# First version of a hand-synchronised two-layer LSTM kernel with softmax-free attention, pipelined FFN and residuals

A Trainium2 kernel in raw Bass, reviewed for correctness before it was run.

## The reference

~~~python
import numpy as np
import jax
import jax.numpy as jnp
def _softmax(x, axis=-1):
    return jax.nn.softmax(x, axis=axis)
def _gelu(x):
    return jax.nn.gelu(x, approximate=True)
def _silu(x):
    return jax.nn.silu(x)
def _sigmoid(x):
    return jax.nn.sigmoid(x)
def _layernorm(x, axis=-1, eps=1e-05):
    m = jnp.mean(x, axis=axis, keepdims=True)
    v = jnp.var(x, axis=axis, keepdims=True)
    return (x - m) / jnp.sqrt(v + eps)
def _scatter_add(tgt, idx, src, axis=0):
    return tgt.at[idx].add(src)
def _segment_sum(src, seg, n):
    return jax.ops.segment_sum(src, seg, n)
kernel_name = 'mk_adaln_attn_ffn_d1_seqx_r8_466056'
def setup_inputs(seed: int=0):
    np.random.seed(seed)
    _w = jnp.asarray
    def _rec_inputs():
        import jax
        import jax.numpy as jnp
        _rk = jax.random.key(seed)
        x = -0.0003929 + 0.9999 * jax.random.normal(jax.random.fold_in(_rk, 1), (16, 128, 128), jnp.float32)
        _lenS = 128 - jax.random.randint(jax.random.fold_in(_rk, 7), (16,), 0, max(1, 128 // 4) + 1, jnp.int32)
        _lenS2 = 128 - jax.random.randint(jax.random.fold_in(_rk, 8), (16,), 0, max(1, 128 // 4) + 1, jnp.int32)
        cond_1024 = 0.00513981 + 1.0024 * jax.random.normal(jax.random.fold_in(_rk, 11), (16, 128), jnp.float32)
        return (x, cond_1024)
    x, cond_1024 = _rec_inputs()
    def _L0_cond_setup():
        import jax, jax.numpy as jnp
        import numpy as np
        D = 128
        H = 128
        key = jax.random.key(seed)
        k1, k2, k3, k4 = jax.random.split(key, 4)
        x = jax.random.normal(k1, (32, 64, D), dtype=jnp.float32)
        h0 = jax.random.normal(k2, (32, H), dtype=jnp.float32)
        Wx = jax.random.normal(k3, (D, 4 * H), dtype=jnp.float32) / jnp.sqrt(float(D))
        Wh = jax.random.normal(k4, (H, 4 * H), dtype=jnp.float32) / jnp.sqrt(float(H))
        b = jnp.zeros((4 * H,), dtype=jnp.float32)
        return {'x': x, 'h0': h0, 'Wx': Wx, 'Wh': Wh, 'b': b}
    _L0_cond_all = _L0_cond_setup()
    _L0_cond_in = {k: v for k, v in _L0_cond_all.items() if k in ('Wx', 'Wh', 'b')}
    del _L0_cond_all
    def _L0_attn_setup():
        import jax, jax.numpy as jnp
        import numpy as np
        import math
        IN_DIM = 128
        LATENT_DIM = 32
        OUT_DIM = 128
        def _kaiming(key, fan_out, fan_in):
            std = math.sqrt(2.0 / fan_in)
            return jax.random.normal(key, (fan_out, fan_in), dtype=jnp.float32) * std
        key = jax.random.key(seed)
        kx, kt, kp, kg = jax.random.split(key, 4)
        x = jax.random.normal(kx, (8, 512, IN_DIM), dtype=jnp.float32)
        W_theta = _kaiming(kt, LATENT_DIM, IN_DIM)
        W_phi = _kaiming(kp, LATENT_DIM, IN_DIM)
        W_g = _kaiming(kg, OUT_DIM, IN_DIM)
        return {'x': x, 'W_theta': W_theta, 'W_phi': W_phi, 'W_g': W_g}
    _L0_attn_all = _L0_attn_setup()
    _L0_attn_in = {k: v for k, v in _L0_attn_all.items() if k in ('W_theta', 'W_phi', 'W_g')}
    del _L0_attn_all
    def _L0_cond2_setup():
        import jax, jax.numpy as jnp
        import numpy as np
        import math
        N, T, D, H = (64, 64, 128, 128)
        key = jax.random.key(seed)
        k1, k2, k3, k4 = jax.random.split(key, 4)
        x = jax.random.normal(k1, (N, T, D), dtype=jnp.float32)
        h0 = jax.random.normal(k2, (N, H), dtype=jnp.float32)
        Wx = jax.random.normal(k3, (D, 4 * H), dtype=jnp.float32) / math.sqrt(D)
        Wh = jax.random.normal(k4, (H, 4 * H), dtype=jnp.float32) / math.sqrt(H)
        b = jnp.zeros((4 * H,), dtype=jnp.float32)
        return {'x': x, 'h0': h0, 'Wx': Wx, 'Wh': Wh, 'b': b}
    _L0_cond2_all = _L0_cond2_setup()
    _L0_cond2_in = {k: v for k, v in _L0_cond2_all.items() if k in ('Wx', 'Wh', 'b')}
    del _L0_cond2_all
    def _L0_ffn_setup():
        import jax, jax.numpy as jnp
        import numpy as np
        HIDDEN = 128
        INTER = 512
        key = jax.random.key(seed)
        k1, k2, k3, k4, k5 = jax.random.split(key, 5)
        hidden_states = jax.random.normal(k1, (4, 256, HIDDEN), dtype=jnp.float32)
        W1 = jax.random.normal(k2, (HIDDEN, INTER), dtype=jnp.float32) * (1.0 / np.sqrt(HIDDEN))
        b1 = jax.random.normal(k3, (INTER,), dtype=jnp.float32) * 0.02
        W2 = jax.random.normal(k4, (INTER, HIDDEN), dtype=jnp.float32) * (1.0 / np.sqrt(INTER))
        b2 = jax.random.normal(k5, (HIDDEN,), dtype=jnp.float32) * 0.02
        return {'hidden_states': hidden_states, 'W1': W1, 'b1': b1, 'W2': W2, 'b2': b2}
    _L0_ffn_all = _L0_ffn_setup()
    _L0_ffn_in = {k: v for k, v in _L0_ffn_all.items() if k in ('W1', 'b1', 'W2', 'b2')}
    del _L0_ffn_all
    return {'x': x, 'cond_1024': cond_1024, 'L0_cond_Wx': _L0_cond_in['Wx'], 'L0_cond_Wh': _L0_cond_in['Wh'], 'L0_cond_b': _L0_cond_in['b'], 'L0_attn_W_theta': _L0_attn_in['W_theta'], 'L0_attn_W_phi': _L0_attn_in['W_phi'], 'L0_attn_W_g': _L0_attn_in['W_g'], 'L0_cond2_Wx': _L0_cond2_in['Wx'], 'L0_cond2_Wh': _L0_cond2_in['Wh'], 'L0_cond2_b': _L0_cond2_in['b'], 'L0_ffn_W1': _L0_ffn_in['W1'], 'L0_ffn_b1': _L0_ffn_in['b1'], 'L0_ffn_W2': _L0_ffn_in['W2'], 'L0_ffn_b2': _L0_ffn_in['b2']}
def reference(x, cond_1024, L0_cond_Wx, L0_cond_Wh, L0_cond_b, L0_attn_W_theta, L0_attn_W_phi, L0_attn_W_g, L0_cond2_Wx, L0_cond2_Wh, L0_cond2_b, L0_ffn_W1, L0_ffn_b1, L0_ffn_W2, L0_ffn_b2):
    import jax
    import jax.numpy as jnp
    def _L0_cond_ref(x, h0, Wx, Wh, b):
        import jax, jax.numpy as jnp
        import numpy as np
        D = 128
        H = 128
        Hdim = h0.shape[1]
        x_proj = jnp.einsum('ntd,df->ntf', x, Wx) + b
        def step(carry, xp_t):
            prev_h, prev_c = carry
            h_bar = xp_t + prev_h @ Wh
            i = jax.nn.sigmoid(h_bar[:, 0:Hdim])
            f = jax.nn.sigmoid(h_bar[:, Hdim:2 * Hdim])
            o = jax.nn.sigmoid(h_bar[:, 2 * Hdim:3 * Hdim])
            g = jnp.tanh(h_bar[:, 3 * Hdim:4 * Hdim])
            next_c = f * prev_c + i * g
            next_h = o * jnp.tanh(next_c)
            return ((next_h, next_c), next_h)
        c0 = jnp.zeros_like(h0)
        xs = jnp.swapaxes(x_proj, 0, 1)
        _, hs = jax.lax.scan(step, (h0, c0), xs)
        return jnp.swapaxes(hs, 0, 1)
    def _L0_attn_ref(x, W_theta, W_phi, W_g):
        import jax, jax.numpy as jnp
        import numpy as np
        import math
        IN_DIM = 128
        LATENT_DIM = 32
        OUT_DIM = 128
        def _kaiming(key, fan_out, fan_in):
            std = math.sqrt(2.0 / fan_in)
            return jax.random.normal(key, (fan_out, fan_in), dtype=jnp.float32) * std
        theta_x = jnp.einsum('bnf,lf->bnl', x, W_theta)
        phi_x = jnp.einsum('bnf,lf->bnl', x, W_phi)
        fun_g_x = jnp.einsum('bnf,of->bno', x, W_g)
        scale = 1.0 / math.sqrt(IN_DIM)
        att = jnp.einsum('bnl,bml->bnm', theta_x, phi_x) * scale
        return jnp.einsum('bnm,bmo->bno', att, fun_g_x)
    def _L0_cond2_ref(x, h0, Wx, Wh, b):
        import jax, jax.numpy as jnp
        import numpy as np
        import math
        N, T, D, H = (64, 64, 128, 128)
        Hdim = h0.shape[1]
        c0 = jnp.zeros_like(h0)
        xW = jnp.einsum('ntd,dk->tnk', x, Wx) + b
        def step(carry, xw_t):
            prev_h, prev_c = carry
            a = xw_t + prev_h @ Wh
            i = jax.nn.sigmoid(a[:, :Hdim])
            f = jax.nn.sigmoid(a[:, Hdim:2 * Hdim])
            o = jax.nn.sigmoid(a[:, 2 * Hdim:3 * Hdim])
            g = jnp.tanh(a[:, 3 * Hdim:])
            next_c = f * prev_c + i * g
            next_h = o * jnp.tanh(next_c)
            return ((next_h, next_c), next_h)
        _, hs = jax.lax.scan(step, (h0, c0), xW)
        return jnp.transpose(hs, (1, 0, 2))
    def _L0_ffn_ref(hidden_states, W1, b1, W2, b2):
        import jax, jax.numpy as jnp
        import numpy as np
        HIDDEN = 128
        INTER = 512
        h = jax.nn.relu(jnp.einsum('bsh,hi->bsi', hidden_states, W1) + b1)
        return jnp.einsum('bsi,ih->bsh', h, W2) + b2
    x = x + _L0_attn_ref(_L0_cond_ref(x, cond_1024, L0_cond_Wx, L0_cond_Wh, L0_cond_b), L0_attn_W_theta, L0_attn_W_phi, L0_attn_W_g)
    x = x + _L0_ffn_ref(_L0_cond2_ref(x, cond_1024, L0_cond2_Wx, L0_cond2_Wh, L0_cond2_b), L0_ffn_W1, L0_ffn_b1, L0_ffn_W2, L0_ffn_b2)
    return x
_drawn_inputs = setup_inputs
def setup_inputs(seed=0):
    import zlib
    import numpy as np
    out = dict(_drawn_inputs(seed))
    spreads = {'L0_cond_b': (0.0, 0.1), 'L0_cond2_b': (0.0, 0.294)}
    factors = {'L0_ffn_b1': 4.233, 'L0_ffn_b2': 2.885}
    for name, (base, spread) in spreads.items():
        noise = np.random.default_rng([zlib.crc32(name.encode()), seed]).standard_normal(out[name].shape)
        drawn = base * np.exp(spread * noise) if base else spread * noise
        out[name] = jnp.asarray(drawn.astype(out[name].dtype))
    for name, factor in factors.items():
        out[name] = (out[name] * factor).astype(out[name].dtype)
    return out
~~~

## The kernel

A first version; none has passed the check yet.

The kernel keeps the hidden state transposed and runs both 128-step LSTMs as recurrent loops, with input projections for the next eight-step chunk filling spare TensorE time. Sigmoids become tanh through pre-scaled weights, with h and c held at twice their value. Attention has no softmax, so it is reassociated into small per-batch products. The FFN, residual and output store of the previous chunk run inside the second LSTM's loop, and explicit semaphores order all engines and DMAs.

~~~python
import math
from contextlib import ExitStack
import concourse.bass as bass
from concourse import mybir
def build(nc, x, cond, l1_wx, l1_wh, l1_b, w_theta, w_phi, w_g,
          l2_wx, l2_wh, l2_b, f_w1, f_b1, f_w2, f_b2, out):
    f32 = mybir.dt.float32
    ALU = mybir.AluOpType
    ACT = mybir.ActivationFunctionType
    NB, T, D = x.shape
    H = D
    LAT = w_theta.shape[0]
    P = 128
    CH = P // NB
    NCH = T // CH
    ITER = NCH // 2
    STEPS = 2 * CH
    NJ = f_w1.shape[1] // P
    FILL = 2
    GI, GF, GO, GG = range(4)
    FIG = [GG, GF, GI]
    SC_OUT = 1.0 / math.sqrt(D) / 8.0
    ctx = ExitStack()
    with ctx:
        def sb(name, shape, dt=f32):
            return ctx.enter_context(nc.sbuf_tensor(name, shape, dt))
        def ps(name):
            return ctx.enter_context(nc.psum_tensor(name, [P, 512], f32))
        def sem(name):
            return ctx.enter_context(nc.semaphore(name))
        x_rows = sb("x_rows", [P, NCH, D])
        xT = sb("xT", [P, NCH + 1, P])
        x2T = sb("x2T", [P, NCH + 1, P])
        ident = sb("ident", [P, P])
        ones = sb("ones", [P, P])
        wx = [sb(f"wx{n}", [P, 4 * H]) for n in (1, 2)]
        wh = [sb(f"wh{n}", [P, 4 * H]) for n in (1, 2)]
        bias = [sb(f"bias{n}", [P, 4 * H]) for n in (1, 2)]
        cond_rows = sb("cond_rows", [NB, H])
        h0 = sb("h0", [P, NB])
        wtp = sb("wtp", [P, 2, D])
        wg_rows = sb("wg_rows", [P, D])
        proj = sb("proj", [P, 2, D])
        w1 = sb("w1", [P, NJ * P])
        w2 = sb("w2", [P, NJ, D])
        b1 = sb("b1", [P, NJ])
        b2 = sb("b2", [P, D])
        gates = sb("gates", [P, 2, 4 * NB])
        ogate = sb("ogate", [P, NB])
        prods = sb("prods", [P, 2 * NB])
        tanhc = sb("tanhc", [P, NB])
        ring = sb("ring", [P, STEPS, NB])
        hist = sb("hist", [P, NCH, P])
        hpg = sb("hpg", [P, 2, 2, 2 * D])
        pb = sb("pb", [P, NB, D])
        xin = sb("xin", [P, 2, P])
        xres = sb("xres", [P, 2, P])
        relu = sb("relu", [P, NJ, P])
        y_sb = sb("y_sb", [P, 2, D])
        fig = [ps("fig0"), ps("fig1")]
        ob = [ps("ob0"), ps("ob1")]
        bankU, bankV, bankY, bankW = ps("bankU"), ps("bankV"), ps("bankY"), ps("bankW")
        s_id = sem("s_id")
        s_w1l = sem("s_w1l")
        s_w2l = sem("s_w2l")
        s_x0 = sem("s_x0")
        s_xr = sem("s_xr")
        s_setA = sem("s_setA")
        s_setB = sem("s_setB")
        s_scale = sem("s_scale")
        s_tr = sem("s_tr")
        s_trc = sem("s_trc")
        fig_ready = [sem("fig_ready1"), sem("fig_ready2")]
        o_ready = [sem("o_ready1"), sem("o_ready2")]
        gates_done = [sem("gates_done1"), sem("gates_done2")]
        tanh_done = [sem("tanh_done1"), sem("tanh_done2")]
        prod_done = [sem("prod_done1"), sem("prod_done2")]
        c_ready = [sem("c_ready1"), sem("c_ready2")]
        h_ready = [sem("h_ready1"), sem("h_ready2")]
        hist_saved = sem("hist_saved")
        a_mm1 = sem("a_mm1")
        a_cp1 = sem("a_cp1")
        a_mm2 = sem("a_mm2")
        a_cp2 = sem("a_cp2")
        a_mm3 = sem("a_mm3")
        x2_done = sem("x2_done")
        xin_loaded = sem("xin_loaded")
        xres_loaded = sem("xres_loaded")
        xp_done = sem("xp_done")
        u_ready = sem("u_ready")
        relu_done = sem("relu_done")
        y_ready = sem("y_ready")
        y_copied = sem("y_copied")
        y_stored = sem("y_stored")
        block = ctx.enter_context(nc.Block())
        def gate_cols(g):
            return slice(g * H, (g + 1) * H)
        x_tb = x.rearrange("b (c t) d -> t b c d", t=CH)
        out_tb = out.rearrange("b (c t) d -> c t b d", t=CH)
        @block.sync
        def _(sp):
            sp.dma_start(cond_rows[:], cond).then_inc(s_x0, 16)
            for t in range(CH):
                sp.dma_start(x_rows[NB * t:NB * t + NB, :, :], x_tb[t]).then_inc(s_xr, 16)
            with sp.Fori(0, ITER) as i:
                for half in range(2):
                    sp.wait_ge(h_ready[0], i * STEPS + (CH * (half + 1) + 1))
                    sp.dma_start(hist[:, bass.ds(i * 2 + half, 1), :],
                                 ring[:, CH * half:CH * half + CH, :].rearrange("p t b -> p (t b)").unsqueeze(1)
                                 ).then_inc(hist_saved, 16)
            sp.wait_ge(x2_done, NB)
            sp.dma_start(xin[:, 0, :], x2T[:, 0, :]).then_inc(xin_loaded, 16)
            def bring(i, half):
                c = i * 2 + half
                sp.wait_ge(y_ready, c)
                sp.dma_start(xres[:, half:half + 1, :], x2T[:, bass.ds(c, 1), :]).then_inc(xres_loaded, 16)
                sp.wait_ge(xp_done, c)
                sp.dma_start(xin[:, 1 - half:2 - half, :], x2T[:, bass.ds(c + 1, 1), :]).then_inc(xin_loaded, 16)
            def store(c, slot, count):
                sp.wait_ge(y_copied, count)
                sp.dma_start(out_tb[c], y_sb[:, slot, :]).then_inc(y_stored, 16)
            bring(0, 0)
            bring(0, 1)
            store(0, 0, 2)
            with sp.Fori(1, ITER) as i:
                bring(i, 0)
                c1 = sp.snap(i * 2 - 1)
                sp.wait_ge(y_copied, c1 + 2)
                sp.dma_start(out_tb[bass.ds(c1, 1)].rearrange("o t b d -> (o t) b d"), y_sb[:, 1, :]).then_inc(y_stored, 16)
                bring(i, 1)
                c2 = sp.snap(i * 2)
                sp.wait_ge(y_copied, c2 + 2)
                sp.dma_start(out_tb[bass.ds(c2, 1)].rearrange("o t b d -> (o t) b d"), y_sb[:, 0, :]).then_inc(y_stored, 16)
            store(NCH - 1, 1, NCH + 1)
            sp.wait_ge(y_stored, 16 * NCH)
        @block.gpsimd
        def _(pool):
            nc.gpsimd.memset(ident[:], 0.0).then_inc(s_id, 1)
            pool.wait_ge(s_id, 1)
            nc.gpsimd.affine_select(out=ident[:], in_=ident[:], compare_op=ALU.not_equal, fill=1.0, base=0,
                                    pattern=[[-1, P]], channel_multiplier=1).then_inc(s_id, 1)
            nc.gpsimd.memset(bias[1][:], 0.0).then_inc(s_setA, 1)
            nc.gpsimd.memset(wtp[:], 0.0).then_inc(s_setA, 1)
            pool.wait_ge(s_setA, 2)
            pool.dma_start(bias[1][0:1, :], l2_b.unsqueeze(0)).then_inc(s_w2l, 16)
            pool.dma_start(wtp[0:LAT, 0, :], w_theta).then_inc(s_w2l, 16)
            pool.dma_start(wtp[0:LAT, 1, :], w_phi).then_inc(s_w2l, 16)
            pool.dma_start(wg_rows[:], w_g).then_inc(s_w2l, 16)
            pool.dma_start(wx[1][:], l2_wx).then_inc(s_w2l, 16)
            pool.dma_start(wh[1][:], l2_wh).then_inc(s_w2l, 16)
            pool.dma_start(w1[:], f_w1).then_inc(s_w2l, 16)
            pool.dma_start(w2[:], f_w2.rearrange("(j p) d -> p j d", p=P)).then_inc(s_w2l, 16)
            pool.dma_start(b1[:], f_b1.rearrange("(j p) -> p j", p=P), allow_slow_non_contiguous=True).then_inc(s_w2l, 16)
            pool.dma_start(b2[:], f_b2.unsqueeze(0).broadcast_to([P, D])).then_inc(s_w2l, 16)
            nc.gpsimd.memset(xT[:, NCH, :], 0.0).then_inc(s_setB, 1)
            nc.gpsimd.memset(x2T[:, NCH, :], 0.0).then_inc(s_setB, 1)
            nc.gpsimd.memset(xres[:, 1, :], 0.0).then_inc(s_setB, 1)
            pool.wait_ge(s_w2l, 160)
            for n, src in enumerate((wx[1], wh[1], bias[1])):
                by = 0.5 if n == 1 else 1.0
                nc.gpsimd.tensor_scalar(src[:, 0:3 * H], src[:, 0:3 * H], 0.5 * by, None, ALU.mult).then_inc(s_setB, 1)
                if n == 1:
                    nc.gpsimd.tensor_scalar(src[:, 3 * H:], src[:, 3 * H:], by, None, ALU.mult).then_inc(s_setB, 1)
            nc.gpsimd.tensor_scalar(w1[:], w1[:], 0.5, None, ALU.mult).then_inc(s_setB, 1)
        SETB = 3 + 5
        @block.tensor
        def _(pe):
            def project_gate(layer, p, g, rhs):
                if g == GO:
                    dst = ob[p][:, 0:P]
                    first = True
                else:
                    k = FIG.index(g)
                    dst = fig[p][:, 0:3 * P].rearrange("p (t g b) -> p t g b", g=3, b=NB)[:, :, k, :]
                    first = k == 0
                r = rhs.rearrange("p (t b) -> p t b", b=NB) if g != GO else rhs
                o = ones[:, :].rearrange("p (t b) -> p t b", b=NB) if g != GO else ones[:, :]
                nc.tensor.matmul(dst, wx[layer][:, gate_cols(g)], r, start=first, stop=False, skip_group_check=True)
                return nc.tensor.matmul(dst, bias[layer][:, gate_cols(g)], o, start=False, stop=False,
                                        skip_group_check=True)
            def step(layer, s, count):
                p, t = s // CH, s % CH
                prev = ring[:, (s - 1) % STEPS, :]
                pe.wait_ge(h_ready[layer], count)
                for k, g in enumerate(FIG):
                    c0 = (3 * t + k) * NB
                    last = nc.tensor.matmul(fig[p][:, c0:c0 + NB], wh[layer][:, gate_cols(g)], prev,
                                            start=False, stop=True, skip_group_check=True)
                last.then_inc(fig_ready[layer], 1)
                nc.tensor.matmul(ob[p][:, NB * t:NB * t + NB], wh[layer][:, gate_cols(GO)], prev,
                                 start=False, stop=True, skip_group_check=True).then_inc(o_ready[layer], 1)
            pe.wait_ge(s_id, 2)
            pe.wait_ge(s_x0, 16)
            nc.tensor.transpose(bankW[:, 0:NB], cond_rows[:], ident[0:NB, 0:NB]).then_inc(s_tr, 1)
            pe.wait_ge(s_xr, 16 * CH)
            for q in range(NCH // 4):
                bank = (bankU, bankV)[q % 2]
                if q >= 2:
                    pe.wait_ge(s_trc, q)
                for c in range(4):
                    last = nc.tensor.transpose(bank[:, c * P:c * P + P], x_rows[:, 4 * q + c, :], ident[:])
                last.then_inc(s_tr, 1)
            pe.wait_ge(s_trc, 2)
            pe.wait_ge(s_scale, 6)
            for g in FIG + [GO]:
                project_gate(0, 0, g, xT[:, 0, :])
            pe.wait_ge(s_trc, 1 + NCH // 4)
            pe.wait_ge(s_setB, 1)
            with pe.Fori(0, ITER) as i:
                for s in range(STEPS):
                    p, t = s // CH, s % CH
                    step(0, s, i * STEPS + (s + 1))
                    if t < 4:
                        g = (FIG + [GO])[t]
                        rhs = xT[:, bass.ds(i * 2 + (p + 1), 1), :].rearrange("p c n -> p (c n)")
                        project_gate(0, 1 - p, g, rhs)
                    else:
                        for _ in range(FILL):
                            nc.tensor.matmul(bankW[:, 0:P], ones[:], ident[:], start=True, stop=True)
            pe.wait_ge(s_w2l, 160)
            nc.tensor.matmul(bankU[:, 0:P], wtp[:, 1, :], wtp[:, 0, :], start=True, stop=True).then_inc(s_tr, 1)
            nc.tensor.transpose(bankV[:, 0:P], wg_rows[:], ident[:]).then_inc(s_tr, 1)
            pe.wait_ge(s_trc, 3 + NCH // 4)
            pe.wait_ge(hist_saved, 16 * NCH)
            hist_b = hist[:].rearrange("p c (t b) -> p b (c t)", b=NB)
            mm1 = [bankU, bankV]
            for pair in range(NB // 2):
                if pair >= 2:
                    pe.wait_ge(a_cp1, pair - 1)
                for k in range(2):
                    last = nc.tensor.matmul(mm1[pair % 2][:, 256 * k:256 * k + 256], hist_b[:, 2 * pair + k, :],
                                            proj[:].rearrange("p a n -> p (a n)"), start=True, stop=True)
                last.then_inc(a_mm1, 1)
                if pair >= 1:
                    q = pair - 1
                    pe.wait_ge(a_cp1, q + 1)
                    if q >= 2:
                        pe.wait_ge(a_cp2, q - 1)
                    for k in range(2):
                        last = nc.tensor.matmul((bankY, bankW)[q % 2][:, P * k:P * k + P], hpg[:, q % 2, k, 0:D],
                                                hpg[:, q % 2, k, D:2 * D], start=True, stop=True)
                    last.then_inc(a_mm2, 1)
            q = NB // 2 - 1
            pe.wait_ge(a_cp1, q + 1)
            pe.wait_ge(a_cp2, q - 1)
            for k in range(2):
                last = nc.tensor.matmul((bankY, bankW)[q % 2][:, P * k:P * k + P], hpg[:, q % 2, k, 0:D],
                                        hpg[:, q % 2, k, D:2 * D], start=True, stop=True)
            last.then_inc(a_mm2, 1)
            for b in range(NB):
                pe.wait_ge(a_cp2, b // 2 + 1)
                if b >= 2:
                    pe.wait_ge(x2_done, b - 1)
                nc.tensor.matmul((bankU, bankV)[b % 2][:, 0:P], pb[:, b, :], hist_b[:, b, :],
                                 start=True, stop=True).then_inc(a_mm3, 1)
            pe.wait_ge(s_setB, SETB)
            pe.wait_ge(xin_loaded, 16)
            for g in FIG + [GO]:
                last = project_gate(1, 0, g, xin[:, 0, :])
            last.then_inc(xp_done, 1)
            def ffn_up(half, j):
                return nc.tensor.matmul((bankU, bankV)[j // 2][:, P * (j % 2):P * (j % 2) + P],
                                        w1[:, j * P:j * P + P],
                                        ring[:, CH * half:CH * half + CH, :].rearrange("p t b -> p (t b)"),
                                        start=True, stop=True)
            def ffn_down(j):
                return nc.tensor.matmul(bankY[:, 0:D], relu[:, j, :], w2[:, j, :], start=False, stop=(j == NJ - 1))
            def residual(half):
                return nc.tensor.matmul(bankY[:, 0:D], xres[:, half, :], ident[:], start=True, stop=False)
            with pe.Fori(0, ITER) as i:
                for s in range(STEPS):
                    p, t = s // CH, s % CH
                    step(1, s, i * STEPS + (s + 1))
                    c = i * 2 + p
                    if t == 0:
                        for j in range(2):
                            last = ffn_up(1 - p, j)
                        last.then_inc(u_ready, 1)
                    if t == 1:
                        for j in range(2, 4):
                            last = ffn_up(1 - p, j)
                        last.then_inc(u_ready, 1)
                    if t == 2:
                        pe.wait_ge(xres_loaded, c * 16)
                        pe.wait_ge(y_copied, c)
                        residual(1 - p)
                    if t == 3:
                        pe.wait_ge(relu_done, c * 4 + 2)
                        ffn_down(0)
                        ffn_down(1)
                    if t == 4:
                        pe.wait_ge(relu_done, c * 4 + 4)
                        ffn_down(2)
                        ffn_down(3).then_inc(y_ready, 1)
                    if t == 5:
                        pe.wait_ge(xin_loaded, c * 16 + 32)
                        project_gate(1, 1 - p, FIG[0], xin[:, 1 - p, :])
                    if t == 6:
                        project_gate(1, 1 - p, FIG[1], xin[:, 1 - p, :])
                    if t == 7:
                        project_gate(1, 1 - p, FIG[2], xin[:, 1 - p, :])
                        project_gate(1, 1 - p, GO, xin[:, 1 - p, :]).then_inc(xp_done, 1)
            pe.wait_ge(h_ready[1], T + 1)
            for j in range(4):
                last = ffn_up(1, j)
                if j % 2:
                    last.then_inc(u_ready, 1)
            pe.wait_ge(xres_loaded, 16 * NCH)
            pe.wait_ge(y_copied, NCH)
            residual(1)
            for j in range(4):
                if j % 2 == 0:
                    pe.wait_ge(relu_done, 4 * NCH + 2 + j)
                last = ffn_down(j)
            last.then_inc(y_ready, 1)
        @block.scalar
        def _(act):
            act.dma_start(wx[0][:], l1_wx).then_inc(s_w1l, 16)
            act.dma_start(wh[0][:], l1_wh).then_inc(s_w1l, 16)
            act.wait_ge(s_scale, 1)
            act.dma_start(bias[0][0:1, :], l1_b.unsqueeze(0)).then_inc(s_w1l, 16)
            act.wait_ge(s_id, 2)
            nc.scalar.activation(tanhc[:, 0:1], ident[:, 0:1], ACT.Tanh).then_inc(s_setA, 1)
            act.wait_ge(s_tr, 1)
            nc.scalar.mul(h0[:], bankW[:, 0:NB], 2.0).then_inc(s_trc, 1)
            def step(layer, s, n):
                p, t = s // CH, s % CH
                n1 = n + 1
                act.wait_ge(fig_ready[layer], n1)
                nc.scalar.activation(gates[:, s % 2, NB:4 * NB], fig[p][:, 3 * NB * t:3 * NB * (t + 1)],
                                     ACT.Tanh).then_inc(gates_done[layer], 1)
                act.wait_ge(o_ready[layer], n1)
                nc.scalar.activation(ogate[:], ob[p][:, NB * t:NB * t + NB], ACT.Tanh).then_inc(tanh_done[layer], 1)
                act.wait_ge(c_ready[layer], n1)
                nc.scalar.activation(tanhc[:], gates[:, (s + 1) % 2, 0:NB], ACT.Tanh,
                                     scale=0.5).then_inc(tanh_done[layer], 1)
            with act.Fori(0, ITER) as i:
                for s in range(STEPS):
                    step(0, s, i * STEPS + s)
            act.wait_ge(s_tr, 2 + NCH // 4)
            nc.scalar.mul(proj[:, 0, :], bankU[:, 0:P], SC_OUT).then_inc(s_trc, 1)
            act.wait_ge(s_tr, 3 + NCH // 4)
            nc.scalar.copy(proj[:, 1, :], bankV[:, 0:P]).then_inc(s_trc, 1)
            for pair in range(NB // 2):
                act.wait_ge(a_mm1, pair + 1)
                if pair >= 2:
                    act.wait_ge(a_mm2, pair - 1)
                nc.scalar.copy(hpg[:, pair % 2, :, :].rearrange("p a n -> p (a n)"),
                               (bankU, bankV)[pair % 2][:, :]).then_inc(a_cp1, 1)
            with act.Fori(0, ITER) as i:
                for s in range(STEPS):
                    step(1, s, i * STEPS + s)
        @block.vector
        def _(dve):
            nc.vector.memset(bias[0][:], 0.0).then_inc(s_scale, 1)
            nc.vector.memset(ones[:], 1.0).then_inc(s_scale, 1)
            nc.vector.memset(gates[:, 0, 0:NB], 0.0)
            dve.wait_ge(s_w1l, 48)
            for n, src in enumerate((wx[0], wh[0], bias[0])):
                by = 0.5 if n == 1 else 1.0
                nc.vector.tensor_scalar(src[:, 0:3 * H], src[:, 0:3 * H], 0.5 * by, None, ALU.mult).then_inc(s_scale, 1)
                if n == 1:
                    nc.vector.tensor_scalar(src[:, 3 * H:], src[:, 3 * H:], by, None, ALU.mult).then_inc(s_scale, 1)
            dve.wait_ge(s_trc, 1)
            nc.vector.tensor_copy(ring[:, STEPS - 1, :], h0[:]).then_inc(h_ready[0], 1)
            for q in range(NCH // 4):
                dve.wait_ge(s_tr, 2 + q)
                nc.vector.tensor_copy(xT[:, 4 * q:4 * q + 4, :].rearrange("p c n -> p (c n)"),
                                      (bankU, bankV)[q % 2][:, :]).then_inc(s_trc, 1)
            def step(layer, s, n, extra_wait=None):
                p = s % 2
                n1 = n + 1
                dve.wait_ge(gates_done[layer], n1)
                nc.vector.scalar_tensor_tensor(out=prods[:], in0=gates[:, p, 2 * NB:4 * NB], scalar=1.0,
                                               in1=gates[:, p, 0:2 * NB], op0=ALU.add,
                                               op1=ALU.mult).then_inc(prod_done[layer], 1)
                dve.wait_ge(prod_done[layer], n1)
                nc.vector.scalar_tensor_tensor(out=gates[:, 1 - p, 0:NB], in0=prods[:, 0:NB], scalar=0.5,
                                               in1=prods[:, NB:2 * NB], op0=ALU.mult,
                                               op1=ALU.add).then_inc(c_ready[layer], 1)
                if extra_wait:
                    dve.wait_ge(*extra_wait)
                dve.wait_ge(tanh_done[layer], n * 2 + 2)
                nc.vector.scalar_tensor_tensor(out=ring[:, s, :], in0=ogate[:], scalar=1.0, in1=tanhc[:],
                                               op0=ALU.add, op1=ALU.mult).then_inc(h_ready[layer], 1)
            with dve.Fori(0, ITER) as i:
                for s in range(STEPS):
                    step(0, s, i * STEPS + s, (hist_saved, i * 32 ) if s % CH == 0 else None)
            dve.wait_ge(hist_saved, 16 * NCH)
            nc.vector.tensor_copy(ring[:, STEPS - 1, :], h0[:]).then_inc(h_ready[1], 1)
            nc.vector.memset(gates[:, 0, 0:NB], 0.0)
            for pair in range(NB // 2):
                dve.wait_ge(a_mm2, pair + 1)
                nc.vector.tensor_copy(pb[:, 2 * pair:2 * pair + 2, :].rearrange("p a n -> p (a n)"),
                                      (bankY, bankW)[pair % 2][:, 0:2 * P]).then_inc(a_cp2, 1)
            xb = xT[:, 0:NCH, :].rearrange("p c (t b) -> p b (c t)", b=NB)
            x2b = x2T[:, 0:NCH, :].rearrange("p c (t b) -> p b (c t)", b=NB)
            for b in range(NB):
                dve.wait_ge(a_mm3, b + 1)
                nc.vector.tensor_tensor(out=x2b[:, b, :], in0=(bankU, bankV)[b % 2][:, 0:P], in1=xb[:, b, :],
                                        op=ALU.add).then_inc(x2_done, 1)
            dve.wait_ge(s_setB, SETB)
            def relu_block(j):
                nc.vector.tensor_scalar(relu[:, j, :], (bankU, bankV)[j // 2][:, P * (j % 2):P * (j % 2) + P],
                                        b1[:, j:j + 1], 0.0, ALU.add, ALU.max).then_inc(relu_done, 1)
            with dve.Fori(0, ITER) as i:
                for s in range(STEPS):
                    p, t = s // CH, s % CH
                    step(1, s, i * STEPS + s)
                    c = i * 2 + p
                    if t == 0:
                        dve.wait_ge(u_ready, c * 2 + 1)
                        relu_block(0)
                    if t == 1:
                        relu_block(1)
                        dve.wait_ge(u_ready, c * 2 + 2)
                        relu_block(2)
                    if t == 2:
                        relu_block(3)
                    if t == 5:
                        dve.wait_ge(y_ready, c + 1)
                        nc.vector.tensor_tensor(out=y_sb[:, 1 - p, :], in0=bankY[:, 0:D], in1=b2[:],
                                                op=ALU.add).then_inc(y_copied, 1)
            for j in range(4):
                if j % 2 == 0:
                    dve.wait_ge(u_ready, 2 * NCH + 1 + j // 2)
                relu_block(j)
            dve.wait_ge(y_ready, NCH + 1)
            nc.vector.tensor_tensor(out=y_sb[:, 1, :], in0=bankY[:, 0:D], in1=b2[:], op=ALU.add).then_inc(y_copied, 1)
_INS = ['x', 'cond_1024', 'L0_cond_Wx', 'L0_cond_Wh', 'L0_cond_b', 'L0_attn_W_theta', 'L0_attn_W_phi', 'L0_attn_W_g',
        'L0_cond2_Wx', 'L0_cond2_Wh', 'L0_cond2_b', 'L0_ffn_W1', 'L0_ffn_b1', 'L0_ffn_W2', 'L0_ffn_b2']
def kernel(**inputs):
    import numpy as _np
    import concourse.bacc as _bacc
    from concourse import mybir as _mybir
    from concourse.bass_utils import run_bass_kernel_spmd as _run
    nc = _bacc.Bacc("TRN2", target_bir_lowering=False, num_devices=1)
    arrays, args = {}, []
    for name in _INS:
        a = _np.ascontiguousarray(inputs[name])
        arrays[f"in_{name}_dram"] = a
        args.append(nc.dram_tensor(f"in_{name}_dram", a.shape, _mybir.dt.from_np(a.dtype), kind="ExternalInput").ap())
    x = inputs['x']
    out = nc.dram_tensor("out_0_dram", tuple(x.shape), _mybir.dt.float32, kind="ExternalOutput").ap()
    build(nc, *args, out)
    r = _run(nc, [arrays], core_ids=[0])
    return r.results[0]["out_0_dram"]
~~~

## The check

The check is the build for the chip, then a run in the instruction-level simulator with its race detector on. The run must end, and the outputs must be finite and agree with the reference within bounds. The ways it can end:

A. it passes
B. a data race: two accesses to the same memory (SBUF, PSUM or DRAM) that nothing orders, a PSUM bank conflict among them
C. a semaphore race: a wait that different increments can meet, or an increment or clear that is not ordered with a wait and can change what the wait sees
D. deadlock or hang: instructions wait on each other for ever, whether the build finds the cycle, the simulator stops, or the run times out
E. NaN or inf turns up in an output or on the way
F. wrong values: finite, but they differ from the reference by more than the check allows
G. a read of memory that was never written or still holds another tile's data, or an access out of bounds
H. the build refuses the kernel: no space, an operand or instruction that the hardware rules do not allow, or a check of the builder such as low-precision accumulation
I. the chip stops the program with an error

## The review, before the run

**Arithmetic, safe.**
- `prods` and the 0.5 factor give 2c, `scale=0.5` undoes it, and `ring` holds 2h.
- `wh` carries the extra 0.5, `w1` carries 0.5, and `SC_OUT` divides by 8 for three factors of 2h.
- `proj` = WpᵀWt, then `pb`, then `mm3` reproduces the attention in transposed layout.
- The `(c t)` views merge to step 16.

**PSUM, safe.**
- Eight one-bank tensors fill PSUM exactly.
- In `fig`, only k == 0 has `start=True`. The other gates find their bits clear, overwrite, then accumulate bias and recurrence.
- PE refills `fig[1-p]` only after `h_ready`, which implies ACT finished reading it.
- `bankU`/`bankV` reuse is covered by `s_trc`, `a_cp1`, `x2_done` and the `h_ready` chain. `bankY` reuse is covered by `a_cp2` in attention and by `y_copied` from one FFN chunk to the next.

**Counts, safe.**
- `s_scale` reaches 2+4 = 6, `s_setB` 3+5 = 8, `s_w2l` 10×16 = 160.
- `s_tr` and `s_trc` both end at 7. ACT and DVE both increment `s_trc`, but DVE first waits for ACT's 1, so that order is fixed.
- `tanh_done` gains 2 per step against `n * 2 + 2`.
- `hist_saved` at `i * 32` is the sum of every transfer issued so far when s = 0.
- `xres_loaded` ends at 256, `y_ready` and `y_copied` at 17. Tracing SP's bring/store order against phases 0 to 3 finds no cycle.

**Uninitialised reads, safe.** Chunk NCH of `xT` and `x2T` is zeroed, as are `xres[:, 1]` and c. The chunk −1 FFN result is finite and never stored.

**Doubtful: `s_setA`.** Pool issues `memset(bias[1])` and `memset(wtp)`, each `.then_inc(s_setA, 1)`, then `pool.wait_ge(s_setA, 2)`, then DMAs rows into both tensors. ACT's table warm-up `activation(tanhc[:, 0:1], ident[:, 0:1], ACT.Tanh).then_inc(s_setA, 1)` increments the same semaphore.

ACT is released by `s_id >= 2`, which Pool's `affine_select` raises just before those memsets. Nothing places ACT's increment after Pool's wait. There are therefore three increments against a wait for two. The value 2 can mean bias plus wtp, or bias plus ACT.

In the second case the `wtp[0:LAT, ...]` DMAs are issued while the `wtp` memset may still be writing those bytes. Program order does not help, since a DMA is not held for an engine instruction's completion. This is an ambiguous wait at the start of the run, and it may also surface as a write-write race on `wtp`.

**Doubtful: shared DMA semaphores in layer two.** PE in phase 0 at t == 5 waits `xin_loaded >= 32`, meaning the initial load plus chunk 1. SP's `bring(0, 1)` needs only `y_ready >= 1` (PE at t == 4) and `xp_done >= 1`. It may therefore issue chunk 2 on the same semaphore before chunk 1 is known to have landed. `xres_loaded` has the same shape: chunk 1's load can be in flight when phase 1 waits for 16. The Trainium skill's DMA page says an overlapping DMA's increments can fill such a count.

**Doubtful: `y_sb` reuse.** DVE writes `y_sb[:, 1 - p, :]` every second phase, but `y_stored` is waited on only at the end. Phase 3 rewrites slot 0 after chunk 0's store. The only link is that a later `xres` or `xin` DMA on the same queue completed. If queue order is not accepted as ordering, this is a data race, but it comes much later than `s_setA`.

**Builder risk.** The stores pair a DRAM pattern [8, 16, 128] with an SBUF pattern [128, 128]. Element counts match, shapes do not.

The place that deserves least trust is `s_setA`: two engines increment it without order, and the threshold is below the total.

A 5%, B 30%, C 48%, D 3%, E 1%, F 2%, G 2%, H 8%, I 1%

Forecast: C

## The result

The version failed with a semaphore race.

~~~text
SemaphoreRace: Activation (I-721) increments semaphore 105:s_setA from 2 to 3 and is not ordered after Pool (I-172)'s wait for it >= 2, which can be met by Pool (I-169) (incremented it to 1), Pool (I-170) (incremented it to 2) and also by Pool (I-169) (incremented it to 1) and this update: on hardware the wait may pass after either.
~~~

## The repair

A later version passed the same check. Against the failing version:

~~~diff
--- before.py
+++ after.py
@@ -69,7 +69,9 @@
         s_setB = sem("s_setB")
         s_scale = sem("s_scale")
         s_tr = sem("s_tr")
-        s_trc = sem("s_trc")
+        quad_done = sem("quad_done")
+        h0_done = sem("h0_done")
+        proj_done = sem("proj_done")
         fig_ready = [sem("fig_ready1"), sem("fig_ready2")]
         o_ready = [sem("o_ready1"), sem("o_ready2")]
         gates_done = [sem("gates_done1"), sem("gates_done2")]
@@ -77,21 +79,21 @@
         prod_done = [sem("prod_done1"), sem("prod_done2")]
         c_ready = [sem("c_ready1"), sem("c_ready2")]
         h_ready = [sem("h_ready1"), sem("h_ready2")]
-        hist_saved = sem("hist_saved")
+        hist_saved = [sem("hist_saved0"), sem("hist_saved1")]
         a_mm1 = sem("a_mm1")
         a_cp1 = sem("a_cp1")
         a_mm2 = sem("a_mm2")
         a_cp2 = sem("a_cp2")
         a_mm3 = sem("a_mm3")
         x2_done = sem("x2_done")
-        xin_loaded = sem("xin_loaded")
-        xres_loaded = sem("xres_loaded")
+        xin_loaded = [sem("xin_loaded0"), sem("xin_loaded1")]
+        xres_loaded = [sem("xres_loaded0"), sem("xres_loaded1")]
         xp_done = sem("xp_done")
         u_ready = sem("u_ready")
         relu_done = sem("relu_done")
         y_ready = sem("y_ready")
         y_copied = sem("y_copied")
-        y_stored = sem("y_stored")
+        y_stored = [sem("y_stored0"), sem("y_stored1")]
         block = ctx.enter_context(nc.Block())
         def gate_cols(g):
             return slice(g * H, (g + 1) * H)
@@ -107,18 +109,21 @@
                     sp.wait_ge(h_ready[0], i * STEPS + (CH * (half + 1) + 1))
                     sp.dma_start(hist[:, bass.ds(i * 2 + half, 1), :],
                                  ring[:, CH * half:CH * half + CH, :].rearrange("p t b -> p (t b)").unsqueeze(1)
-                                 ).then_inc(hist_saved, 16)
+                                 ).then_inc(hist_saved[half], 16)
             sp.wait_ge(x2_done, NB)
-            sp.dma_start(xin[:, 0, :], x2T[:, 0, :]).then_inc(xin_loaded, 16)
+            sp.dma_start(xin[:, 0, :], x2T[:, 0, :]).then_inc(xin_loaded[0], 16)
+            sp.wait_ge(s_setB, 2)
+            sp.dma_start(xres[:, 1, :], x2T[:, NCH, :]).then_inc(xres_loaded[1], 16)
+            sp.sem_inc(y_stored[1], 16)
             def bring(i, half):
                 c = i * 2 + half
                 sp.wait_ge(y_ready, c)
-                sp.dma_start(xres[:, half:half + 1, :], x2T[:, bass.ds(c, 1), :]).then_inc(xres_loaded, 16)
+                sp.dma_start(xres[:, half:half + 1, :], x2T[:, bass.ds(c, 1), :]).then_inc(xres_loaded[half], 16)
                 sp.wait_ge(xp_done, c)
-                sp.dma_start(xin[:, 1 - half:2 - half, :], x2T[:, bass.ds(c + 1, 1), :]).then_inc(xin_loaded, 16)
+                sp.dma_start(xin[:, 1 - half:2 - half, :], x2T[:, bass.ds(c + 1, 1), :]).then_inc(xin_loaded[1 - half], 16)
             def store(c, slot, count):
                 sp.wait_ge(y_copied, count)
-                sp.dma_start(out_tb[c], y_sb[:, slot, :]).then_inc(y_stored, 16)
+                sp.dma_start(out_tb[c], y_sb[:, slot, :]).then_inc(y_stored[slot], 16)
             bring(0, 0)
             bring(0, 1)
             store(0, 0, 2)
@@ -126,13 +131,14 @@
                 bring(i, 0)
                 c1 = sp.snap(i * 2 - 1)
                 sp.wait_ge(y_copied, c1 + 2)
-                sp.dma_start(out_tb[bass.ds(c1, 1)].rearrange("o t b d -> (o t) b d"), y_sb[:, 1, :]).then_inc(y_stored, 16)
+                sp.dma_start(out_tb[bass.ds(c1, 1)].rearrange("o t b d -> (o t) b d"), y_sb[:, 1, :]).then_inc(y_stored[1], 16)
                 bring(i, 1)
                 c2 = sp.snap(i * 2)
                 sp.wait_ge(y_copied, c2 + 2)
-                sp.dma_start(out_tb[bass.ds(c2, 1)].rearrange("o t b d -> (o t) b d"), y_sb[:, 0, :]).then_inc(y_stored, 16)
+                sp.dma_start(out_tb[bass.ds(c2, 1)].rearrange("o t b d -> (o t) b d"), y_sb[:, 0, :]).then_inc(y_stored[0], 16)
             store(NCH - 1, 1, NCH + 1)
-            sp.wait_ge(y_stored, 16 * NCH)
+            for slot in range(2):
+                sp.wait_ge(y_stored[slot], 16 * (NCH // 2 + slot))
         @block.gpsimd
         def _(pool):
             nc.gpsimd.memset(ident[:], 0.0).then_inc(s_id, 1)
@@ -154,7 +160,6 @@
             pool.dma_start(b2[:], f_b2.unsqueeze(0).broadcast_to([P, D])).then_inc(s_w2l, 16)
             nc.gpsimd.memset(xT[:, NCH, :], 0.0).then_inc(s_setB, 1)
             nc.gpsimd.memset(x2T[:, NCH, :], 0.0).then_inc(s_setB, 1)
-            nc.gpsimd.memset(xres[:, 1, :], 0.0).then_inc(s_setB, 1)
             pool.wait_ge(s_w2l, 160)
             for n, src in enumerate((wx[1], wh[1], bias[1])):
                 by = 0.5 if n == 1 else 1.0
@@ -162,7 +167,7 @@
                 if n == 1:
                     nc.gpsimd.tensor_scalar(src[:, 3 * H:], src[:, 3 * H:], by, None, ALU.mult).then_inc(s_setB, 1)
             nc.gpsimd.tensor_scalar(w1[:], w1[:], 0.5, None, ALU.mult).then_inc(s_setB, 1)
-        SETB = 3 + 5
+        SETB = 2 + 4 + 1
         @block.tensor
         def _(pe):
             def project_gate(layer, p, g, rhs):
@@ -196,15 +201,16 @@
             for q in range(NCH // 4):
                 bank = (bankU, bankV)[q % 2]
                 if q >= 2:
-                    pe.wait_ge(s_trc, q)
+                    pe.wait_ge(quad_done, q - 1)
                 for c in range(4):
                     last = nc.tensor.transpose(bank[:, c * P:c * P + P], x_rows[:, 4 * q + c, :], ident[:])
                 last.then_inc(s_tr, 1)
-            pe.wait_ge(s_trc, 2)
+            pe.wait_ge(quad_done, 1)
             pe.wait_ge(s_scale, 6)
             for g in FIG + [GO]:
                 project_gate(0, 0, g, xT[:, 0, :])
-            pe.wait_ge(s_trc, 1 + NCH // 4)
+            pe.wait_ge(quad_done, NCH // 4)
+            pe.wait_ge(h0_done, 1)
             pe.wait_ge(s_setB, 1)
             with pe.Fori(0, ITER) as i:
                 for s in range(STEPS):
@@ -220,8 +226,9 @@
             pe.wait_ge(s_w2l, 160)
             nc.tensor.matmul(bankU[:, 0:P], wtp[:, 1, :], wtp[:, 0, :], start=True, stop=True).then_inc(s_tr, 1)
             nc.tensor.transpose(bankV[:, 0:P], wg_rows[:], ident[:]).then_inc(s_tr, 1)
-            pe.wait_ge(s_trc, 3 + NCH // 4)
-            pe.wait_ge(hist_saved, 16 * NCH)
+            pe.wait_ge(proj_done, 2)
+            for half in range(2):
+                pe.wait_ge(hist_saved[half], 16 * ITER)
             hist_b = hist[:].rearrange("p c (t b) -> p b (c t)", b=NB)
             mm1 = [bankU, bankV]
             for pair in range(NB // 2):
@@ -254,7 +261,7 @@
                 nc.tensor.matmul((bankU, bankV)[b % 2][:, 0:P], pb[:, b, :], hist_b[:, b, :],
                                  start=True, stop=True).then_inc(a_mm3, 1)
             pe.wait_ge(s_setB, SETB)
-            pe.wait_ge(xin_loaded, 16)
+            pe.wait_ge(xin_loaded[0], 16)
             for g in FIG + [GO]:
                 last = project_gate(1, 0, g, xin[:, 0, :])
             last.then_inc(xp_done, 1)
@@ -281,7 +288,7 @@
                             last = ffn_up(1 - p, j)
                         last.then_inc(u_ready, 1)
                     if t == 2:
-                        pe.wait_ge(xres_loaded, c * 16)
+                        pe.wait_ge(xres_loaded[1 - p], i * 16 + 16)
                         pe.wait_ge(y_copied, c)
                         residual(1 - p)
                     if t == 3:
@@ -293,7 +300,7 @@
                         ffn_down(2)
                         ffn_down(3).then_inc(y_ready, 1)
                     if t == 5:
-                        pe.wait_ge(xin_loaded, c * 16 + 32)
+                        pe.wait_ge(xin_loaded[1 - p], i * 16 + 16 * (p + 1))
                         project_gate(1, 1 - p, FIG[0], xin[:, 1 - p, :])
                     if t == 6:
                         project_gate(1, 1 - p, FIG[1], xin[:, 1 - p, :])
@@ -305,7 +312,7 @@
                 last = ffn_up(1, j)
                 if j % 2:
                     last.then_inc(u_ready, 1)
-            pe.wait_ge(xres_loaded, 16 * NCH)
+            pe.wait_ge(xres_loaded[1], 16 * (ITER + 1))
             pe.wait_ge(y_copied, NCH)
             residual(1)
             for j in range(4):
@@ -320,9 +327,9 @@
             act.wait_ge(s_scale, 1)
             act.dma_start(bias[0][0:1, :], l1_b.unsqueeze(0)).then_inc(s_w1l, 16)
             act.wait_ge(s_id, 2)
-            nc.scalar.activation(tanhc[:, 0:1], ident[:, 0:1], ACT.Tanh).then_inc(s_setA, 1)
+            nc.scalar.activation(tanhc[:, 0:1], ident[:, 0:1], ACT.Tanh)
             act.wait_ge(s_tr, 1)
-            nc.scalar.mul(h0[:], bankW[:, 0:NB], 2.0).then_inc(s_trc, 1)
+            nc.scalar.mul(h0[:], bankW[:, 0:NB], 2.0).then_inc(h0_done, 1)
             def step(layer, s, n):
                 p, t = s // CH, s % CH
                 n1 = n + 1
@@ -338,9 +345,9 @@
                 for s in range(STEPS):
                     step(0, s, i * STEPS + s)
             act.wait_ge(s_tr, 2 + NCH // 4)
-            nc.scalar.mul(proj[:, 0, :], bankU[:, 0:P], SC_OUT).then_inc(s_trc, 1)
+            nc.scalar.mul(proj[:, 0, :], bankU[:, 0:P], SC_OUT).then_inc(proj_done, 1)
             act.wait_ge(s_tr, 3 + NCH // 4)
-            nc.scalar.copy(proj[:, 1, :], bankV[:, 0:P]).then_inc(s_trc, 1)
+            nc.scalar.copy(proj[:, 1, :], bankV[:, 0:P]).then_inc(proj_done, 1)
             for pair in range(NB // 2):
                 act.wait_ge(a_mm1, pair + 1)
                 if pair >= 2:
@@ -361,12 +368,12 @@
                 nc.vector.tensor_scalar(src[:, 0:3 * H], src[:, 0:3 * H], 0.5 * by, None, ALU.mult).then_inc(s_scale, 1)
                 if n == 1:
                     nc.vector.tensor_scalar(src[:, 3 * H:], src[:, 3 * H:], by, None, ALU.mult).then_inc(s_scale, 1)
-            dve.wait_ge(s_trc, 1)
+            dve.wait_ge(h0_done, 1)
             nc.vector.tensor_copy(ring[:, STEPS - 1, :], h0[:]).then_inc(h_ready[0], 1)
             for q in range(NCH // 4):
                 dve.wait_ge(s_tr, 2 + q)
                 nc.vector.tensor_copy(xT[:, 4 * q:4 * q + 4, :].rearrange("p c n -> p (c n)"),
-                                      (bankU, bankV)[q % 2][:, :]).then_inc(s_trc, 1)
+                                      (bankU, bankV)[q % 2][:, :]).then_inc(quad_done, 1)
             def step(layer, s, n, extra_wait=None):
                 p = s % 2
                 n1 = n + 1
@@ -385,8 +392,8 @@
                                                op0=ALU.add, op1=ALU.mult).then_inc(h_ready[layer], 1)
             with dve.Fori(0, ITER) as i:
                 for s in range(STEPS):
-                    step(0, s, i * STEPS + s, (hist_saved, i * 32 ) if s % CH == 0 else None)
-            dve.wait_ge(hist_saved, 16 * NCH)
+                    step(0, s, i * STEPS + s, (hist_saved[s // CH], i * 16) if s % CH == 0 else None)
+            dve.wait_ge(hist_saved[1], 16 * ITER)
             nc.vector.tensor_copy(ring[:, STEPS - 1, :], h0[:]).then_inc(h_ready[1], 1)
             nc.vector.memset(gates[:, 0, 0:NB], 0.0)
             for pair in range(NB // 2):
@@ -418,6 +425,7 @@
                     if t == 2:
                         relu_block(3)
                     if t == 5:
+                        dve.wait_ge(y_stored[1 - p], i * 16)
                         dve.wait_ge(y_ready, c + 1)
                         nc.vector.tensor_tensor(out=y_sb[:, 1 - p, :], in0=bankY[:, 0:D], in1=b2[:],
                                                 op=ALU.add).then_inc(y_copied, 1)
@@ -425,6 +433,7 @@
                 if j % 2 == 0:
                     dve.wait_ge(u_ready, 2 * NCH + 1 + j // 2)
                 relu_block(j)
+            dve.wait_ge(y_stored[1], 16 * ITER)
             dve.wait_ge(y_ready, NCH + 1)
             nc.vector.tensor_tensor(out=y_sb[:, 1, :], in0=bankY[:, 0:D], in1=b2[:], op=ALU.add).then_inc(y_copied, 1)
 _INS = ['x', 'cond_1024', 'L0_cond_Wx', 'L0_cond_Wh', 'L0_cond_b', 'L0_attn_W_theta', 'L0_attn_W_phi', 'L0_attn_W_g',
~~~

## Why

**The lines.** Pool clears two tensors and counts both clears on one semaphore:

`nc.gpsimd.memset(bias[1][:], 0.0).then_inc(s_setA, 1)`
`nc.gpsimd.memset(wtp[:], 0.0).then_inc(s_setA, 1)`
`pool.wait_ge(s_setA, 2)`

After that wait Pool loads `bias[1][0:1, :]` and two blocks of `wtp` by DMA. On ACT, the table warm-up adds to the same semaphore:

`nc.scalar.activation(tanhc[:, 0:1], ident[:, 0:1], ACT.Tanh).then_inc(s_setA, 1)`

**How the message arises.** The three increments total 3, and the wait asks for 2. Pool (I-169) and (I-170), which took the count to 1 and to 2, are the two memsets. Pool (I-172) is the wait. Activation (I-721) is the warm-up.

In the simulated run the warm-up came last, from 2 to 3, so the wait was met by both memsets. ACT's own waits before the warm-up are `act.wait_ge(s_scale, 1)` and `act.wait_ge(s_id, 2)`. Both are met by work that does not follow Pool's wait: a DVE memset, and the `affine_select` that stands before the two Pool memsets. The warm-up may therefore equally come second. The count 2 then means `bias[1]` cleared and ACT warmed up, and says nothing about `wtp`. The message names these two ways of meeting the wait.

**What removes it.** The repaired line is `nc.scalar.activation(tanhc[:, 0:1], ident[:, 0:1], ACT.Tanh)`, with no `then_inc`. `s_setA` now has exactly two increments, both from Pool and both ahead of the wait, so 2 can only mean that both memsets have completed. This is a cure, because the wait now guards what its threshold counts. Nothing is lost, since no other wait uses `s_setA`.

**What has nothing to do with this message.**
- `s_trc` becomes `quad_done`, `h0_done` and `proj_done`. In the failing version DVE waits for ACT's first increment before adding its four. ACT's last two follow PE's wait for 5. By that trace the old counts were unambiguous.
- `hist_saved`, `xin_loaded`, `xres_loaded` and `y_stored` become one semaphore per slot. "DMA: Bandwidth & Descriptors" in the Trainium skill asks for one semaphore per in-flight slot, because a later DMA's early engine completions can fill an earlier DMA's count. The old `xin_loaded` and `xres_loaded` waits had that shape. At t == 5 of the first phase, PE waits for 32 while SP may already have issued the third load on the same semaphore.
- The new `dve.wait_ge(y_stored[1 - p], i * 16)` guards a rewrite of `y_sb`, which previously had no wait on its store. `sp.sem_inc(y_stored[1], 16)` evens out the count, because chunk −1 fills slot 1 without being stored.
- The DMA of `x2T[:, NCH, :]` into `xres[:, 1, :]` replaces the Pool memset, and `SETB` drops from 8 to 7 to match.

**Not settled.** The report names one race only. No run shows the failing version with just the `s_setA` increment removed. Whether the shared DMA semaphores or the `y_sb` rewrite would have been reported next is not run. That all the changes together pass is shown.

## On a chip

Whether it could do harm on a chip is not known: if the warm-up's increment lands before the `wtp` memset completes, the wait no longer holds back the DMAs of `w_theta` and `w_phi`, and zeros, if any landed after their data, would erase weights without an error. This rests on the code and on the Trainium skill's "GPSIMD Engine Reference", which says that a Pool instruction's completion gates only what waits on its semaphore and does not hold back the next Pool instruction. No run shows wrong output, and how often the warm-up would win is not known. Nor is it known whether zeros can still be on their way when the DMA's data lands: the same page says that a pair of Q7 cores generates a Pool DMA's descriptors, and that a core starts the next instruction when it has finished its own share of the last.

## The review in hindsight

The review forecast C and named the fault. The deciding step was to count every increment of `s_setA` across engines, "three increments against a wait for two", and then to ask what orders ACT's increment after Pool's wait. It answered that with the `s_id >= 2` release. Its two readings of the value 2, bias plus wtp or bias plus ACT, are the two that the tool prints.

One small omission is that ACT also waits for `s_scale >= 1` before the warm-up. That wait is met by a DVE memset, which does not follow Pool's wait, so the conclusion stands.

The review also flagged `xin_loaded`, `xres_loaded` and the `y_sb` reuse. The later version changed all three, but no run shows that any of them would have failed on its own.

## What to carry to other kernels

For each semaphore, list every increment on every engine and compare the total with each wait's threshold. Where the total exceeds the threshold, each surplus increment that could stand in for a counted one must be ordered after the wait or after the increments that the wait counts, or the count does not say which producers have finished. Look hardest at set-up code, where a side instruction such as a table warm-up borrows a semaphore that nobody needs it to raise. Give each in-flight DMA slot its own semaphore, since a later transfer's partial increments can fill an earlier one's count.
